# A change to a kernel

A Trainium2 kernel in raw Bass. Each change is traced through the code before it is run; then its result is given, and at the end why.

## The inputs

From the reference program:

~~~python
kernel_name = 'mk_vit_tower_cls_d2_tok_img1024_r4_653138'
~~~

The reference program's inputs, by name, type and shape:

~~~text
x: float32 [32, 3, 96, 96]
cls_tok: float32 [1, 1, 256]
L0_tok_cls_token: float32 [1, 1, 256]
L0_tok_cls_pos_embedding: float32 [1, 1, 256]
L0_tok_ln1_g: float32 [768]
L0_tok_ln1_b: float32 [768]
L0_tok_W: float32 [768, 256]
L0_tok_bias: float32 [256]
L0_tok_ln2_g: float32 [256]
L0_tok_ln2_b: float32 [256]
L0_attn_w_qkv: float32 [384, 256]
L0_attn_w_proj: float32 [256, 256]
L0_attn_q_gain: float32 [16]
L0_ffn_gate_w: float32 [8, 256]
L0_ffn_shared_gate: float32 [512, 256]
L0_ffn_shared_up: float32 [512, 256]
L0_ffn_shared_down: float32 [256, 512]
L0_ffn_r_gate: float32 [8, 512, 256]
L0_ffn_r_up: float32 [8, 512, 256]
L0_ffn_r_down: float32 [8, 256, 512]
L1_attn_wq: float32 [256, 256]
L1_attn_bq: float32 [256]
L1_attn_wk: float32 [256, 256]
L1_attn_bk: float32 [256]
L1_attn_wv: float32 [256, 256]
L1_attn_bv: float32 [256]
L1_attn_wo: float32 [256, 256]
L1_attn_bo: float32 [256]
L1_ffn_qweights: int32 [6, 256, 256]
L1_ffn_scales: float32 [6, 256, 16]
L1_ffn_biases: float32 [6, 256]
L1_ffn_lora_a: float32 [6, 32, 256]
L1_ffn_lora_b: float32 [6, 256, 32]
L1_ffn_ln_gamma: float32 [3, 256]
L1_ffn_ln_beta: float32 [3, 256]
~~~

## The kernel

This version passes the check below. Parts that the changes do not touch are left out, as marked.

~~~python
from contextlib import ExitStack
import numpy as np
import concourse.bass as bass
from concourse import mybir
ALU = mybir.AluOpType
ACT = mybir.ActivationFunctionType
AX = mybir.AxisListType
F32 = mybir.dt.float32
BF16 = mybir.dt.bfloat16
I32 = mybir.dt.int32
U32 = mybir.dt.uint32
P = 128
IMAGES = 32
GRID = 6
PATCHES = GRID * GRID
SEQ = PATCHES + 2
D = 256
KD = D // P
PATCH_DIM = 3 * 16 * 16
KP = PATCH_DIM // P
TOKENS = SEQ * IMAGES
NT = (TOKENS + P - 1) // P
PATCH_TILES = PATCHES * IMAGES // P
PADDED = NT * P
POS_TILE = P // IMAGES
HEADS, KV_HEADS, HD = 16, 4, 16
# ... lines 27 to 32 left out
EXPERTS = 8
EXPERT_COLS = 2 * KD * F + KF * D
SLOT_TILES = (PADDED - EXPERTS) // P + EXPERTS
FFN_BLOCKS = 3
LORA = 32
ROUND = 1.5 * 2.0 ** 23
LN_EPS = 1e-5
F32_EPS = float(np.finfo(np.float32).eps)
def constants():
# ... lines 42 to 56 left out
    ident = np.eye(P)
    upper = (np.arange(P)[:, None] < np.arange(P)[None]).astype(np.float32)
    ones = np.ones((P, P))
    half = np.arange(P) // KEYPAD
    den = np.concatenate([np.repeat((half == i)[:, None], HD, 1) for i in range(2)], 1)
    left8 = np.tile(EXPERTS - np.arange(EXPERTS), (P, 1))
    below = np.tile((np.arange(EXPERTS)[None, :] < np.arange(EXPERTS)[:, None]).reshape(1, -1), (P, 1))
# ... lines 64 to 70 stand in the diff
        cols.append(a)
        where[name] = (at, a.shape[1])
        at += a.shape[1]
    c["tables"] = np.concatenate(cols, 1)
    s = seq[::IMAGES][:SEQ]
# ... lines 76 to 83 left out
class Signal:
    CREDIT = 2
    def __init__(self, nc, ctx, name, after=None, count=0):
        self.sem = after.sem if after else ctx.enter_context(nc.semaphore(name))
        self.start = after.start + count if after else self.CREDIT
    def done(self, tile):
        return tile + 1 + self.start
    def free(self, tile, depth=2):
        return tile + 1 + self.start - depth
class Transfers:
    def __init__(self, nc, ctx, name):
        self.sem = ctx.enter_context(nc.semaphore(name))
    def done(self, n):
        return 16 * n + 32
class Load:
    def __init__(self, nc, ctx, name, transfers):
        self.sem, self.all = ctx.enter_context(nc.semaphore("loaded_" + name)), 16 * transfers
class Steps:
    def __init__(self, nc, ctx, name):
        self.sem = ctx.enter_context(nc.semaphore(name))
        self.base, self.k, self.total, self.looping = 0, 0, 0, False
    def loop(self, first, steps):
        self.total += self.k
        self.first, self.steps, self.k, self.looping = first, steps, 0, True
    def turn(self, j):
        if self.looping:
            self.base, self.k = self.total + (j - self.first) * self.steps, 0
    def close(self, turns):
        assert self.k == self.steps, (self.k, self.steps)
        self.total += turns * self.steps
        self.base, self.k, self.looping = self.total, 0, False
    def one(self):
        self.k += 1
        return 1
    def sofar(self):
        return self.base + self.k
def tower(nc, ins, out):
    ctx = ExitStack()
    with ctx:
        def sb(name, shape, dt=F32):
            return ctx.enter_context(nc.sbuf_tensor(name, shape, dt))
# ... lines 125 to 134 stand in the diff
            transfers.append(s)
            return s
        def signal(name, after=None, count=0):
            s = Signal(nc, ctx, name, after, count)
            if after is None:
                signals.append(s)
            return s
        def view(region, at, *shape):
            n = int(np.prod(shape))
            letters = "abcd"[:len(shape)]
            ap = region[:, at:at + n]
            if len(shape) == 1:
                return ap
            return ap.rearrange(f"p ({' '.join(letters)}) -> p {' '.join(letters)}", **dict(zip(letters, shape)))
        psum = ctx.enter_context(nc.psum_tensor("psum", [P, 8, 512], F32))
        tab = sb("tab", [P, TABLES["tables"].shape[1]])
        def table(name):
            a, n = WHERE[name]
            return tab[:, a:a + n]
        rot = table("rot").rearrange("p (t c d) -> p t c d", t=NT, c=2)
        ident, upper, ones = table("ident"), table("upper"), table("ones")
        den_ones, left8 = table("den"), table("left8")
# ... lines 157 to 162 stand in the diff
        ownb = sb("ownb", [P, 8 * IMAGES], BF16)
        identb = sb("identb", [P, P], BF16)
        h = sb("h", [P, NT, D])
        hst = sb("hst", [P, NT, 2])
        rstd = sb("rstd", [P, NT])
        var_eps = sb("var_eps", [P, NT])
        minus_half = sb("minus_half", [P, 32])
        bn6 = sb("bn6", [P, 2, 2, 6])
        hst6 = sb("hst6", [P, NT, 6])
        gate = sb("gate", [P, 1])
        zeros = sb("zeros", [P, D])
        front = sb("front", [P, PATCH_TILES * PATCH_DIM + PATCH_TILES * D + KP * D])
# ... lines 175 to 183 left out
        ring = sb("ring", [P, 5632])
# ... lines 185 to 188 left out
        moved = view(front, 0, NT, D)
# ... lines 190 to 340 left out
        rstd_ready = [signal(f"rstd_ready{i}") for i in range(5)]
        def rows_ready(dve, step, n):
            dve.wait_ge(step.sem, step.sofar())
            nc.vector.memset(gate[:, :], 0.0)
            for t in range(NT):
                nc.vector.bn_aggr(hst[:, t, :], hst6[:, t, :]).then_inc(step.sem, step.one())
            dve.wait_ge(step.sem, step.sofar())
            nc.vector.tensor_scalar(var_eps[:, :], hst[:, :, 1], LN_EPS, None, ALU.add).then_inc(hst_ready[n].sem, 1)
        def rows_rstd(pool, n):
            pool.wait_ge(hst_ready[n].sem, hst_ready[n].done(0))
            nc.gpsimd.tensor_tensor(rstd[:, :], var_eps[:, :], minus_half[:, 0:NT], ALU.pow).then_inc(rstd_ready[n].sem, 1)
# ... lines 352 to 411 left out
            def turn(j, us):
                n = len(us)
                pool.wait_ge(tok_stats.sem, tok_stats.done(j))
                nc.gpsimd.tensor_tensor(tok_rstd[:, 0:n], tok_var[:, 0:n], minus_half[:, 0:n], ALU.pow).then_inc(tok_rstd_ready.sem, 1)
                pool.wait_ge(tok_stats2.sem, tok_stats2.done(j))
                nc.gpsimd.tensor_tensor(tok_rstd2[:, 0:n], tok_var2[:, 0:n], minus_half[:, 0:n], ALU.pow).then_inc(tok_rstd2_ready.sem, 1)
# ... lines 418 to 443 left out
            def turn(j, us):
                for u in us:
                    t = 2 * j + u
                    act.wait_ge(tok_turned.sem, tok_turned.done(t))
                    act.wait_ge(tok_projected.sem, tok_projected.free(t))
                    nc.scalar.copy(tok_xT[u][:, 0:4, :], psum[:, 2 * u, :])
                    nc.scalar.copy(tok_xT[u][:, 4:KP, :], psum[:, 2 * u + 1, 0:2 * P]).then_inc(tok_xT_ready.sem, 1)
# ... lines 451 to 532 left out
    minus_half[:, 0:1].rearrange("p (a o) -> p a o", o=1).to_broadcast((P, 2, HK)), ALU.pow).then_inc(qkv_rs_ready.sem, 1)
# ... lines 534 to 765 left out
        MOE_CHUNKS = [(a, min(2 * P, TOKENS - a)) for a in range(0, TOKENS, 2 * P)]
        MOE_EARLY = 3
        SHARED_EARLY = 2 * MOE_EARLY
        GROUPS = 2 * len(MOE_CHUNKS) + SLOT_TILES
# ... lines 770 to 794 left out
        moe_normed, moe_turned, moe_xT_ready = Count("moe_normed"), Count("moe_turned"), Count("moe_xT_ready")
        moe_logits, moe_top_ready, moe_tanh = Count("moe_logits"), Count("moe_top_ready"), Count("moe_tanh")
        moe_score_ready, moe_scaled = Count("moe_score_ready"), Count("moe_scaled")
        upto_ready, ranked, slots_ready = Count("upto_ready"), Count("ranked"), Count("slots_ready")
        experts_of_ready = Count("experts_of_ready")
        gate_done, up_done, silu_done, hidden_done = Count("gate_done"), Count("up_done"), Count("silu_done"), Count("hidden_done")
        sh_down, sh_added = Count("sh_down"), Count("sh_added")
        sl_turned, sl_xT_ready = Count("sl_turned"), Count("sl_xT_ready")
        sl_hidden_turned, sl_hT_ready = Count("sl_hidden_turned"), Count("sl_hT_ready")
        sl_down, sl_y_ready = Count("sl_down"), Count("sl_y_ready")
        rows_moved = sem("rows_moved")
        rows_back = [sem(f"rows_back{c}") for c in range(NT // 2)]
# ... lines 807 to 822 left out
        def moe_vector(dve, step):
# ... lines 824 to 904 left out
            for g in range(GROUPS + 1):
# ... lines 906 to 909 left out
                if g >= 1 and slot_step(g - 1) is not None:
                    t = slot_step(g - 1)
                    dve.wait_ge(sl_down.sem, sl_down.done(t))
                    if t >= 2:
                        dve.wait_ge(slot_out[t % 2], 16 * (t // 2))
                    nc.vector.tensor_copy(sl_y[t % 2], psum[:, 2, 0:D]).then_inc(sl_y_ready.sem, 1)
                if g >= 1 and shared_step(g - 1) is not None and shared_step(g - 1)[1] == 1:
# ... lines 917 to 930 stand in the diff
            pool.wait_ge(zeroed.sem, zeroed.all)
            for t in range(NT):
                pool.wait_ge(moe_scaled.sem, moe_scaled.done(t))
                nc.gpsimd.indirect_dma_start(xs_dram, bass.IndirectOffsetOnAxis(ap=slot_of[:, t:t + 1], axis=0),
                                             moved[:, t, :], None).then_inc(rows_moved, 16)
            pool.wait_ge(rows_moved, 16 * NT)
            pool.wait_ge(slot_out[0], 16 * ((SLOT_TILES + 1) // 2))
# ... lines 938 to 954 left out
            sp.dma_start(l1_bias[:, :], ins["l1_bias"]).then_inc(l_l1.sem, 16)
# ... lines 956 to 960 left out
            sp.dma_start(ffn_q, ins["ffn_q"]).then_inc(l_ffn.sem, 16)
            sp.dma_start(ffn_s, ins["ffn_s"]).then_inc(l_ffn.sem, 16)
# ... lines 963 to 1126 left out
        l1_wT = front[:, 8192:9216].bitcast(BF16).rearrange("p (k d) -> p k d", k=KD)
        l1_bias = sb("l1_bias", [P, 6])
# ... lines 1129 to 1133 left out
        ffn_q = view(experts, 0, 3072).bitcast(I32)
        ffn_s = view(experts, 3072, 3072)
        ffn_w = view(experts, 3072, 2 * FFN_BLOCKS, KD, D)
        l1_x = view(experts, 6144, NT, D)
        l1_f = view(experts, 8704, 6, PADDED)
        l1_s = view(experts, 16384, NT, HEADS * IMAGES)
        l1_xT = experts[:, 21504:22784].bitcast(BF16).rearrange("p (k n) -> p k n", k=KD)
        l1_o = view(front, 3840, NT, D)
        small = sb("small", [P, 48])
        w_amax = sb("w_amax", [P, 8])
        w_s = sb("w_s", [P, 8])
        w_inv = sb("w_inv", [P, 8])
        b_s = sb("b_s", [P, 6])
        b_inv = sb("b_inv", [P, 6])
        b_off = sb("b_off", [P, 6])
        peak_in = sb("peak_in", [P, 3])
        peak_row = sb("peak_row", [P, 1])
        peak_diag = sb("peak_diag", [P, 3])
        peaks = sb("peaks", [P, 3])
        tile_peak = sb("tile_peak", [P, NT])
# ... lines 1154 to 1157 left out
        l1_w_ready = signal("l1_w_ready")
        peak_cand = signal("peak_cand")
# ... lines 1160 to 1166 stand in the diff
            nc.vector.tensor_reduce(peak_row[0:n, :], psum[0:n, 7, 0:P], AX.X, ALU.max).then_inc(step.sem, step.one())
            dve.wait_ge(step.sem, step.sofar())
            nc.vector.tensor_scalar(peak_diag[0:n, 0:n], ident[0:n, 0:n], peak_row[0:n, 0:1], None, ALU.mult).then_inc(peak_diag_ready.sem, 1)
            dve.wait_ge(peak_spread.sem, peak_spread.done(i))
            nc.vector.tensor_copy(peaks[:, 0:n], psum[:, 7, 0:n]).then_inc(step.sem, step.one())
            dve.wait_ge(step.sem, step.sofar())
        def peak_tensor(pe, which, n):
            i = BINS[which]
            pe.wait_ge(peak_cand.sem, peak_cand.done(i))
            nc.tensor.transpose(psum[0:n, 7, 0:P], peak_in[:, 0:n], ident).then_inc(peak_turned.sem, 1)
            pe.wait_ge(peak_diag_ready.sem, peak_diag_ready.done(i))
            nc.tensor.matmul(psum[:, 7, 0:n], ones[0:n, :], peak_diag[0:n, 0:n], start=True, stop=True).then_inc(peak_spread.sem, 1)
# ... lines 1179 to 1205 left out
        def l1_weights_tensor(pe, t):
# ... lines 1207 to 1210 left out
            if i == 0:
                pe.wait_ge(sh_added.sem, sh_added.done(MOE_EARLY - 1))
            else:
                pe.wait_ge(l1_w_ready.sem, l1_w_ready.done(i - 1))
            bank = psum[:, 3, :].bitcast(BF16)
            for k in range(KD):
# ... lines 1217 to 1357 stand in the diff
        sm_v = [sm(1, u) for u in range(2)]
        sm_r = [sm(2, u) for u in range(2)]
# ... lines 1360 to 1372 left out
        sm_whole = signal("sm_whole")
        sm_power = signal("sm_power")
# ... lines 1375 to 1381 stand in the diff
        def by_head(ap):
            return ap.rearrange("p (g n) -> p g n", g=HEADS)
# ... lines 1384 to 1390 stand in the diff
            nc.vector.memset(pow_b[:, :], 127.0 * 2.0 ** 23).then_inc(step.sem, step.one())
            nc.vector.reciprocal(small[:, 24:25], peaks[:, 0:1]).then_inc(step.sem, step.one())
            nc.vector.tensor_tensor(small[:, 25:26], small[:, 9:10], small[:, 10:11], ALU.mult).then_inc(step.sem, step.one())
            dve.wait_ge(step.sem, step.sofar())
            nc.vector.tensor_scalar(kq, small[:, 24:25], 127.0, None, ALU.mult).then_inc(step.sem, step.one())
            nc.vector.scalar_tensor_tensor(aw_s, peaks[:, 0:1], HD ** -0.5 / 127.0, small[:, 25:26], ALU.mult, ALU.mult).then_inc(step.sem, step.one())
# ... lines 1397 to 1483 left out
        def l1_softmax_scalar(act):
            act.wait_ge(sm_scale_ready.sem, sm_scale_ready.done(0))
            with act.Fori(0, NT // 2) as j:
# ... lines 1487 to 1496 left out
                for u in range(2):
                    act.wait_ge(sm_poly.sem, sm_poly.done(2 * j + u))
                    nc.scalar.activation(sm_z[u], sm_z[u], ACT.Relu, bias=cq_i).then_inc(sm_relu.sem, 1)
        pv_f = [view(ring, u * N1, N1) for u in range(2)]
        pv_b = [view(ring, 1024 + u * N1 // 2, N1 // 2).bitcast(BF16) for u in range(2)]
        pv_t = [view(ring, 1536 + u * N1 // 2, N1 // 2).bitcast(BF16) for u in range(2)]
        pv_v = [view(ring, 2048 + u * P, P).bitcast(BF16).rearrange("p (c n) -> p c n", c=KD) for u in range(2)]
# ... lines 1504 to 1514 stand in the diff
            nc.vector.reciprocal(small[:, 44:45], peaks[:, 0:1]).then_inc(step.sem, step.one())
            nc.vector.scalar_tensor_tensor(ps_vs, peaks[:, 0:1], 1.0 / (128.0 * 127.0), small[:, 11:12], ALU.mult, ALU.mult).then_inc(step.sem, step.one())
            dve.wait_ge(step.sem, step.sofar())
            nc.vector.tensor_scalar(k_inv, small[:, 44:45], 127.0, None, ALU.mult).then_inc(pv_scale_ready.sem, 1)
            step.loop(0, 2)
            with dve.Fori(0, NT // 2) as j:
                step.turn(j)
# ... lines 1522 to 1559 left out
            peak_tensor(pe, "probs", 1)
# ... lines 1561 to 1649 left out
        def l1_out_tensor(pe):
# ... lines 1651 to 1654 left out
            with pe.Fori(0, NT // 2) as j:
                for u in range(2):
# ... lines 1657 to 1659 left out
                    for k in range(KD):
                        tr = nc.tensor.transpose(psum[:, 4 + u, :].bitcast(BF16)[:, k * P:(k + 1) * P], o_b[u][:, k * P:(k + 1) * P], identb[:, :])
# ... lines 1662 to 1669 left out
        B = FFN_BLOCKS
# ... lines 1671 to 1674 left out
        ffn_xT = view(experts, 16384, KD, PADDED)
# ... lines 1676 to 1680 left out
        ffn_mean = sb("ffn_mean", [P, B])
# ... lines 1682 to 1696 stand in the diff
            a, n = FFN_CHUNKS[c]
# ... lines 1698 to 1704 stand in the diff
                    if n >= 2:
                        pe.wait_ge(lora_stored.sem, lora_stored.done(n - 2))
                    nc.tensor.matmul(psum[:, 5 + n % 2, 0:D], lora_a[0:LORA, i, k * P:(k + 1) * P], lora_b[0:LORA, i, :], start=True, stop=False)
                    nc.tensor.matmul(psum[:, 5 + n % 2, 0:D], ident, ffn_w[:, i, k, :], start=False, stop=True).then_inc(lora_added.sem, 1)
            pe.wait_ge(l_ffn_cols.sem, l_ffn_cols.all)
            pe.wait_ge(lora_stored.sem, lora_stored.done(2 * B * KD - 1))
            for c in range(KD):
                tr = nc.tensor.transpose(psum[:, 5, c * 4 * B:(c + 1) * 4 * B], ffn_in[:, c * P:(c + 1) * P], ident[0:4 * B, 0:4 * B])
            tr.then_inc(ffn_cols_turned.sem, 1)
            pe.wait_ge(ffn_cols_ready.sem, ffn_cols_ready.done(0))
            nc.tensor.matmul(psum[:, 6, 0:4 * B * KD], ones, ffn_cols[:, :, :], start=True, stop=True).then_inc(ffn_cols_summed.sem, 1)
        def lora_scalar(act):
            for i in range(2 * B):
                for k in range(KD):
                    n = KD * i + k
                    act.wait_ge(lora_added.sem, lora_added.done(n))
                    total = lora_sum[:, i // 2, k:k + 1] if i % 2 == 0 else None
# ... lines 1722 to 1724 left out
            act.wait_ge(lora_stored.sem, lora_stored.done(2 * B * KD - 1))
            nc.scalar.mul(lora_mean[:, :, :], lora_sum[:, :, :], -1.0 / D).then_inc(lora_meaned.sem, 1)
            act.wait_ge(lora_meaned.sem, lora_meaned.done(0))
            for b in range(B):
                for k in range(KD):
                    nc.scalar.activation(ffn_w[:, 2 * b, k, :], ffn_w[:, 2 * b, k, :], ACT.Identity, bias=lora_mean[:, b, k:k + 1]).then_inc(ffn_w_ready.sem, 1)
# ... lines 1731 to 1739 stand in the diff
            nc.vector.tensor_reduce(ffn_mean[:, :], sums, AX.X, ALU.add).then_inc(step.sem, step.one())
            dve.wait_ge(step.sem, step.sofar())
            nc.vector.scalar_tensor_tensor(ffn_first_b[:, :, :], ffn_mean[:, :].rearrange("p (b o) -> p b o", o=1).to_broadcast((P, B, KD)),
                                           -1.0 / D, ffn_cols[:, 0:2 * B:2, :], ALU.mult, ALU.add).then_inc(ffn_bias_ready.sem, 1)
        def ffn_vector(dve, step):
            dve.wait_ge(rstd_ready[3].sem, rstd_ready[3].done(0))
# ... lines 1746 to 1820 left out
            def summed(n):
                pe.wait_ge(ffn_squared.sem, ffn_squared.done(n))
                if n >= 2:
                    pe.wait_ge(ffn_var_ready.sem, ffn_var_ready.done(n - 2))
                for u in range(2):
                    for k in range(KD):
                        mm = nc.tensor.matmul(psum[:, 2 + n % 2, u:u + 1], ffn_sq[n % 2][:, k, u * P:(u + 1) * P], ones[:, 0:1],
                                              start=(k == 0), stop=(k == KD - 1))
                mm.then_inc(ffn_summed.sem, 1)
# ... lines 1830 to 1931 left out
        def _(pool):
            setup_pool(pool)
            tok_pool(pool)
            qkv_pool(pool)
# ... lines 1936 to 1942 stand in the diff
        @block.scalar
        def _(act):
            tok_scalar(act)
            qkv_scalar(act)
# ... lines 1947 to 1955 stand in the diff
            ffn_scalar(act)
        @block.tensor
        def _(pe):
            setup_tensor(pe)
            tok_tensor(pe)
            qkv_tensor(pe)
# ... lines 1962 to 1970 stand in the diff
        @block.vector
        def _(dve):
            step = Steps(nc, ctx, "vector_steps")
            setup_vector(dve, step)
            tok_vector(dve, step)
            qkv_vector(dve, step)
# ... lines 1977 to 1982 stand in the diff
            l1_softmax_vector(dve, step)
# ... lines 1984 to 2033 left out
~~~

## The check

Each version is built for the chip and then run in the instruction-level simulator with its race detector on. The run must end, and the outputs must be finite and agree with the reference within bounds. A version can fail by a data race, a semaphore race, a deadlock, NaN or inf, wrong values, a read of memory that it has not written, or a refusal by the build. The simulator fills memory that was never written with NaN and refuses most reads of bytes that still belong to an earlier tile. The race detector takes semaphore waits and drains, with what follows from them, as order. Queue order serves between TensorE's matmuls and transposes, except in the row-tile case below; on another engine it does not order a compute instruction's write after an earlier compute instruction's read, whatever the distance. It also counts as data races, when nothing orders them, two engines on one PSUM bank and 32-partition quadrant, reads included; two matmuls from different row tiles of one tiling mode into one bank and quadrant; and two Pool instructions in which different Q7 cores both read or both write the same 16 partitions, the cores being counted from each operand's start partition. A wait on an engine's compute instruction covers its earlier compute instructions. Most reads of SBUF or PSUM bytes last written under another tensor's name are refused, padding included.

## Change 1, to the kernel above

~~~diff
--- before.py
+++ after.py
@@ -64,7 +64,8 @@
     slots = np.tile(np.arange(SLOT_TILES), (P, 1))
     parts = [("rot", rot), ("ident", ident), ("upper", upper), ("ones", ones), ("den", den), ("left8", left8),
              ("below", below), ("slots", slots),
-             ("kv_own", np.arange(P)[:, None] // 32 == np.arange(KV_HEADS)[None])]
+             ("kv_own", np.arange(P)[:, None] // 32 == np.arange(KV_HEADS)[None]),
+             ("odd_even", np.arange(P)[:, None] // HD % 2 == np.arange(2)[None])]
     at, cols, where = 0, [], {}
     for name, a in parts:
         a = a.astype(np.float32)
@@ -125,10 +126,11 @@
         def sem(name):
             return ctx.enter_context(nc.semaphore(name))
         class Count:
-            def __init__(self, name):
-                self.sem = ctx.enter_context(nc.semaphore(name))
+            def __init__(self, name, after=None, total=0):
+                self.sem = after.sem if after else ctx.enter_context(nc.semaphore(name))
+                self.start = after.start + total if after else 0
             def done(self, n):
-                return n + 1
+                return self.start + n + 1
         signals, transfers = [], []
         def transfer(name):
             s = Transfers(nc, ctx, name)
@@ -157,6 +159,7 @@
         below = table("below").rearrange("p (e f) -> p e f", e=EXPERTS)
         slot_ids = table("slots")
         kv_own = table("kv_own")
+        odd_even = table("odd_even")
         maskf = sb("maskf", [P, 4 * SEQ])
         maskb = sb("maskb", [P, 4 * SEQ], BF16)
         ownf = sb("ownf", [P, 8 * IMAGES])
@@ -917,14 +920,6 @@
                     shared_added(shared_step(g - 1)[0])
                 if g < GROUPS and slot_step(g) is not None:
                     l1_weights_vector(dve, step, slot_step(g))
-            for c in range(NT // 2):
-                dve.wait_ge(rows_back[c], 32)
-                dve.wait_ge(sh_added.sem, sh_added.done(c))
-                nc.vector.tensor_tensor(h[:, 2 * c:2 * c + 2, :], h[:, 2 * c:2 * c + 2, :], moved[:, 2 * c:2 * c + 2, :], ALU.add).then_inc(step.sem, step.one())
-                dve.wait_ge(step.sem, step.sofar())
-                for u in range(2):
-                    nc.vector.bn_stats(hst6[:, 2 * c + u, :], h[:, 2 * c + u, :]).then_inc(step.sem, step.one())
-            rows_ready(dve, step, 2)
         def moe_pool(pool):
             rows_rstd(pool, 1)
             pool.wait_ge(slots_ready.sem, slots_ready.done(0))
@@ -1160,7 +1155,7 @@
         peak_turned = signal("peak_turned")
         peak_diag_ready = signal("peak_diag_ready")
         peak_spread = signal("peak_spread")
-        BINS = {"x": 0, "qkv": 1, "scores": 2, "probs": 3, "out": 4}
+        BINS = {"x": 0, "qk": 1, "v": 2, "scores": 3, "probs": 4, "out": 5}
         def peak(dve, step, which, n):
             i = BINS[which]
             dve.wait_ge(peak_turned.sem, peak_turned.done(i))
@@ -1217,141 +1212,187 @@
                 for c in range(2):
                     tr = nc.tensor.transpose(bank[:, k * D + c * P:k * D + c * P + P], l1_wi[i][:, c, k * P:(k + 1) * P], identb[:, :])
             tr.then_inc(l1_w_turned.sem, 1)
-        l1_xb = [view(ring, u * P, P).bitcast(BF16) for u in range(2)]
-        l1_x_ready = signal("l1_x_ready")
-        l1_x_turned = signal("l1_x_turned")
-        l1_xT_ready = signal("l1_xT_ready")
-        l1_projected = signal("l1_projected")
-        l1_f_ready = signal("l1_f_ready")
-        b_off_ready = signal("b_off_ready")
-        CHUNKS = [(0, 512), (512, 512), (1024, 256)]
+        XBANK = [0, 1, 2, 6, 4]
+        l1_xq = [view(ring, u * 2 * D, KD, 2 * P) for u in range(2)]
+        l1_qb = front[:, 0:1280].bitcast(BF16).rearrange("p (c n) -> p c n", c=KD)
+        l1_kb = front[:, 1280:3840].bitcast(BF16).rearrange("p (c h n) -> p c h n", c=KD, h=2)
+        x_cand = sb("x_cand", [P, NT // 2])
+        f_cand = sb("f_cand", [P, 3, 6])
+        neg_mr = sb("neg_mr", [P, NT])
+        round_b = sb("round_b", [P, 1])
+        row_var, row_rstd, row_ready = Count("row_var"), Count("row_rstd"), Count("row_ready")
+        l1_x_done, l1_x_turned = Count("l1_x_done"), Count("l1_x_turned")
+        x_inv_ready, b_off_ready = Count("x_inv_ready"), Count("b_off_ready")
+        l1_xq_ready, l1_xT_ready = Count("l1_xq_ready"), Count("l1_xT_ready")
+        l1_projected, l1_f_ready = Count("l1_projected"), Count("l1_f_ready")
+        qk_inv_ready, qk_biased, qk_ready = Count("qk_inv_ready"), Count("qk_biased"), Count("qk_ready")
+        l1_scored, l1_s_ready, l1_s_peaked = Count("l1_scored"), Count("l1_s_ready"), Count("l1_s_peaked")
+        CHUNKS = [(0, 512), (512, 512), (1024, TOKENS - 1024)]
+        PIECES = [(m, a, n) for a, n in CHUNKS for m in range(4)] + [(m, a, n) for a, n in CHUNKS for m in (4, 5)]
+        PIECE_BANKS = [5, 3, 0, 1, 2, 6, 4]
+        HALVES = [(0, 640), (640, TOKENS - 640)]
         x_s, q_s, aw_s, x0, bq_i, cq_i = (small[:, i:i + 1] for i in range(6))
+        def l1_rows_vector(dve, step):
+            nc.vector.memset(round_b[:, :], ROUND)
+            def summed(c):
+                dve.wait_ge(rows_back[c], 32)
+                dve.wait_ge(sh_added.sem, sh_added.done(c))
+                nc.vector.tensor_tensor(h[:, 2 * c:2 * c + 2, :], h[:, 2 * c:2 * c + 2, :], moved[:, 2 * c:2 * c + 2, :], ALU.add).then_inc(step.sem, step.one())
+                dve.wait_ge(step.sem, step.sofar())
+                for t in (2 * c, 2 * c + 1):
+                    nc.vector.bn_stats(hst6[:, t, :], h[:, t, :]).then_inc(step.sem, step.one())
+                dve.wait_ge(step.sem, step.sofar())
+                nc.vector.memset(gate[:, :], 0.0)
+                for t in (2 * c, 2 * c + 1):
+                    nc.vector.bn_aggr(hst[:, t, :], hst6[:, t, :]).then_inc(step.sem, step.one())
+                dve.wait_ge(step.sem, step.sofar())
+                nc.vector.tensor_scalar(var_eps[:, 2 * c:2 * c + 2], hst[:, 2 * c:2 * c + 2, 1], LN_EPS, None, ALU.add).then_inc(row_var.sem, 1)
+            def centred(c):
+                dve.wait_ge(row_rstd.sem, row_rstd.done(c))
+                nc.vector.scalar_tensor_tensor(neg_mr[:, 2 * c:2 * c + 2], hst[:, 2 * c:2 * c + 2, 0], -1.0, rstd[:, 2 * c:2 * c + 2],
+                                               ALU.mult, ALU.mult).then_inc(row_ready.sem, 1)
+            def peaked(c):
+                dve.wait_ge(l1_x_done.sem, l1_x_done.done(2 * c + 1))
+                nc.vector.tensor_reduce(x_cand[:, c:c + 1], l1_x[:, 2 * c:2 * c + 2, :], AX.XY, ALU.max, apply_absolute_value=True).then_inc(step.sem, step.one())
+            for c in range(NT // 2):
+                summed(c)
+                if c >= 2:
+                    centred(c - 2)
+                if c >= 3:
+                    peaked(c - 3)
+            centred(3)
+            peaked(2)
+            centred(4)
+            peaked(3)
+            peaked(4)
+            nc.vector.memset(l1_qb[:, :, TOKENS:PADDED], 0.0)
+            nc.vector.memset(l1_kb[:, :, :, TOKENS:PADDED], 0.0)
+            dve.wait_ge(step.sem, step.sofar())
+            nc.vector.tensor_reduce(peak_in[:, 0:1], x_cand[:, :], AX.X, ALU.max).then_inc(peak_cand.sem, 1)
+            peak(dve, step, "x", 1)
+        def l1_rows_pool(pool):
+            for c in range(NT // 2):
+                pool.wait_ge(row_var.sem, row_var.done(c))
+                nc.gpsimd.tensor_tensor(rstd[:, 2 * c:2 * c + 2], var_eps[:, 2 * c:2 * c + 2], minus_half[:, 0:2], ALU.pow).then_inc(row_rstd.sem, 1)
+        def l1_rows_scalar(act):
+            for c in range(NT // 2):
+                act.wait_ge(row_ready.sem, row_ready.done(c))
+                for t in (2 * c, 2 * c + 1):
+                    nc.scalar.activation(l1_x[:, t, :], h[:, t, :], ACT.Identity, bias=neg_mr[:, t:t + 1], scale=rstd[:, t:t + 1]).then_inc(l1_x_done.sem, 1)
+        def l1_rows_tensor(pe):
+            for c in range(NT // 2):
+                pe.wait_ge(l1_x_done.sem, l1_x_done.done(2 * c + 1))
+                for u in range(2):
+                    for k in range(KD):
+                        tr = nc.tensor.transpose(psum[:, XBANK[c], k * 2 * P + u * P:k * 2 * P + (u + 1) * P], l1_x[:, 2 * c + u, k * P:(k + 1) * P], ident)
+                tr.then_inc(l1_x_turned.sem, 1)
+            peak_tensor(pe, "x", 1)
         def l1_project_vector(dve, step):
-            dve.wait_ge(rstd_ready[2].sem, rstd_ready[2].done(0))
+            nc.vector.tensor_scalar(x_s, peaks[:, 0:1], 1.0 / 127.0, None, ALU.mult).then_inc(step.sem, step.one())
+            dve.wait_ge(step.sem, step.sofar())
+            nc.vector.reciprocal(small[:, 8:9], x_s).then_inc(x_inv_ready.sem, 1)
+            nc.vector.tensor_scalar(b_s[:, :], w_s[:, 0:6], x_s, None, ALU.mult).then_inc(step.sem, step.one())
+            dve.wait_ge(step.sem, step.sofar())
+            nc.vector.reciprocal(b_inv[:, :], b_s[:, :]).then_inc(step.sem, step.one())
+            dve.wait_ge(step.sem, step.sofar())
+            nc.vector.tensor_tensor(b_off[:, :], l1_bias[:, :], b_inv[:, :], ALU.mult).then_inc(step.sem, step.one())
+            dve.wait_ge(step.sem, step.sofar())
+            nc.vector.tensor_scalar(b_off[:, :], b_off[:, :], ROUND, ROUND, ALU.add, ALU.subtract).then_inc(step.sem, step.one())
+            dve.wait_ge(step.sem, step.sofar())
+            nc.vector.tensor_tensor(b_off[:, :], b_off[:, :], b_s[:, :], ALU.mult).then_inc(b_off_ready.sem, 1)
+            for c in range(NT // 2):
+                dve.wait_ge(l1_xq_ready.sem, l1_xq_ready.done(c))
+                nc.vector.tensor_scalar(l1_xT[:, :, c * 2 * P:(c + 1) * 2 * P], l1_xq[c % 2], ROUND, None, ALU.subtract).then_inc(l1_xT_ready.sem, 1)
+            def peaked(i):
+                m, a, n = PIECES[i]
+                dve.wait_ge(l1_f_ready.sem, l1_f_ready.done(i))
+                j = 2 * (a // 512) + m % 2
+                nc.vector.tensor_reduce(f_cand[:, m // 2, j:j + 1], l1_f[:, m, a:a + n], AX.X, ALU.max, apply_absolute_value=True).then_inc(step.sem, step.one())
+            for i in range(12):
+                peaked(i)
+            dve.wait_ge(step.sem, step.sofar())
+            nc.vector.tensor_reduce(peak_in[:, 0:2], f_cand[:, 0:2, :], AX.X, ALU.max).then_inc(peak_cand.sem, 1)
+            peak(dve, step, "qk", 2)
+            nc.vector.tensor_scalar(small[:, 9:11], peaks[:, 0:2], 1.0 / 127.0, None, ALU.mult).then_inc(step.sem, step.one())
+            dve.wait_ge(step.sem, step.sofar())
+            nc.vector.reciprocal(small[:, 12:14], small[:, 9:11]).then_inc(qk_inv_ready.sem, 1)
+            for i, (a, n) in enumerate(HALVES):
+                dve.wait_ge(qk_biased.sem, qk_biased.done(2 * i + 1))
+                for m in range(2):
+                    nc.vector.tensor_scalar(l1_kb[:, :, m, a:a + n], l1_f[:, 2:4, a:a + n], ROUND, odd_even[:, m:m + 1], ALU.subtract, ALU.mult)
+                nc.vector.tensor_scalar(l1_qb[:, :, a:a + n], l1_f[:, 0:2, a:a + n], ROUND, None, ALU.subtract).then_inc(qk_ready.sem, 1)
+            for i in range(12, 18):
+                peaked(i)
+            dve.wait_ge(step.sem, step.sofar())
+            nc.vector.tensor_reduce(peak_in[:, 0:1], f_cand[:, 2:3, :], AX.XY, ALU.max).then_inc(peak_cand.sem, 1)
+            peak(dve, step, "v", 1)
+            nc.vector.tensor_scalar(small[:, 11:12], peaks[:, 0:1], 1.0 / 127.0, None, ALU.mult).then_inc(step.sem, step.one())
+            dve.wait_ge(step.sem, step.sofar())
+            nc.vector.reciprocal(small[:, 14:15], small[:, 11:12]).then_inc(step.sem, step.one())
+            dve.wait_ge(step.sem, step.sofar())
+            nc.vector.tensor_scalar(l1_f[:, 4:6, 0:TOKENS], l1_f[:, 4:6, 0:TOKENS], small[:, 14:15], ROUND, ALU.mult, ALU.add).then_inc(step.sem, step.one())
+            nc.vector.memset(l1_f[:, 4:6, TOKENS:PADDED], ROUND).then_inc(step.sem, step.one())
+            dve.wait_ge(step.sem, step.sofar())
+        def l1_project_scalar(act):
+            act.wait_ge(x_inv_ready.sem, x_inv_ready.done(0))
+            for c in range(NT // 2):
+                act.wait_ge(l1_x_turned.sem, l1_x_turned.done(c))
+                if c >= 2:
+                    act.wait_ge(l1_xT_ready.sem, l1_xT_ready.done(c - 2))
+                nc.scalar.activation(l1_xq[c % 2], psum[:, XBANK[c], :].rearrange("p (k n) -> p k n", k=KD), ACT.Identity,
+                                     bias=round_b[:, :], scale=small[:, 8:9]).then_inc(l1_xq_ready.sem, 1)
+            act.wait_ge(b_off_ready.sem, b_off_ready.done(0))
+            for i, (m, a, n) in enumerate(PIECES):
+                act.wait_ge(l1_projected.sem, l1_projected.done(i))
+                nc.scalar.activation(l1_f[:, m, a:a + n], psum[:, PIECE_BANKS[i % 7], 0:n], ACT.Identity,
+                                     bias=b_off[:, m:m + 1], scale=b_s[:, m:m + 1]).then_inc(l1_f_ready.sem, 1)
+            act.wait_ge(qk_inv_ready.sem, qk_inv_ready.done(0))
+            for a, n in HALVES:
+                for m in (1, 0):
+                    nc.scalar.activation(l1_f[:, 2 * m:2 * m + 2, a:a + n], l1_f[:, 2 * m:2 * m + 2, a:a + n], ACT.Identity,
+                                         bias=round_b[:, :], scale=small[:, 12 + m:13 + m]).then_inc(qk_biased.sem, 1)
+        def l1_project_tensor(pe):
+            pe.wait_ge(l1_w_ready.sem, l1_w_ready.done(3))
+            pe.wait_ge(l1_xq_ready.sem, l1_xq_ready.done(NT // 2 - 1))
+            for i, (m, a, n) in enumerate(PIECES):
+                pe.wait_ge(l1_xT_ready.sem, l1_xT_ready.done(min((a + 511) // (2 * P), NT // 2 - 1)))
+                if i >= 7:
+                    pe.wait_ge(l1_f_ready.sem, l1_f_ready.done(i - 7))
+                for k in range(KD):
+                    mm = nc.tensor.matmul(psum[:, PIECE_BANKS[i % 7], 0:n], l1_wT[:, k, m * P:(m + 1) * P], l1_xT[:, k, a:a + n], start=(k == 0), stop=(k == KD - 1))
+                mm.then_inc(l1_projected.sem, 1)
+            peak_tensor(pe, "qk", 2)
+            peak_tensor(pe, "v", 1)
+        def score_banks(t):
+            return psum[:, 4 * (t % 2):4 * (t % 2) + 4, 0:P]
+        def l1_score_vector(dve, step):
             for t in range(NT):
-                nc.vector.tensor_scalar(l1_x[:, t, :], h[:, t, :], hst[:, t, 0:1], rstd[:, t:t + 1], ALU.subtract, ALU.mult).then_inc(step.sem, step.one())
-            dve.wait_ge(step.sem, step.sofar())
-            nc.vector.tensor_reduce(peak_in[:, 0:1], l1_x, AX.XY, ALU.max, apply_absolute_value=True).then_inc(peak_cand.sem, 1)
-            peak(dve, step, "x", 1)
-            nc.vector.tensor_scalar(x_s, peaks[:, 0:1], 1.0 / 127.0, None, ALU.mult).then_inc(step.sem, step.one())
-            dve.wait_ge(step.sem, step.sofar())
-            nc.vector.reciprocal(small[:, 8:9], x_s).then_inc(step.sem, step.one())
-            nc.vector.tensor_scalar(b_s[:, :], w_s[:, 0:6], x_s, None, ALU.mult).then_inc(step.sem, step.one())
-            dve.wait_ge(step.sem, step.sofar())
-            nc.vector.tensor_scalar(l1_x, l1_x, small[:, 8:9], ROUND, ALU.mult, ALU.add).then_inc(step.sem, step.one())
-            nc.vector.reciprocal(b_inv[:, :], b_s[:, :]).then_inc(step.sem, step.one())
-            dve.wait_ge(step.sem, step.sofar())
-            nc.vector.tensor_tensor(b_off[:, :], l1_bias[:, :], b_inv[:, :], ALU.mult).then_inc(step.sem, step.one())
-            dve.wait_ge(step.sem, step.sofar())
-            nc.vector.tensor_scalar(b_off[:, :], b_off[:, :], ROUND, ROUND, ALU.add, ALU.subtract).then_inc(step.sem, step.one())
-            dve.wait_ge(step.sem, step.sofar())
-            nc.vector.tensor_tensor(b_off[:, :], b_off[:, :], b_s[:, :], ALU.mult).then_inc(b_off_ready.sem, 1)
-            with dve.Fori(0, NT // 2) as j:
-                for u in range(2):
-                    t = 2 * j + u
-                    dve.wait_ge(l1_x_turned.sem, l1_x_turned.free(t))
-                    nc.vector.tensor_scalar(l1_xb[u], l1_x[:, t, :], ROUND, None, ALU.subtract).then_inc(l1_x_ready.sem, 1)
-            dve.wait_ge(l1_f_ready.sem, l1_f_ready.done(17))
-            for c in range(3):
-                r = nc.vector.tensor_reduce(peak_in[:, c:c + 1], l1_f[:, 2 * c:2 * c + 2, 0:TOKENS], AX.XY, ALU.max, apply_absolute_value=True)
-            r.then_inc(peak_cand.sem, 1)
-            peak(dve, step, "qkv", 3)
-            nc.vector.tensor_scalar(small[:, 9:12], peaks[:, 0:3], 1.0 / 127.0, None, ALU.mult).then_inc(step.sem, step.one())
-            dve.wait_ge(step.sem, step.sofar())
-            nc.vector.reciprocal(small[:, 12:15], small[:, 9:12]).then_inc(step.sem, step.one())
-            dve.wait_ge(step.sem, step.sofar())
-            for c in range(3):
-                nc.vector.tensor_scalar(l1_f[:, 2 * c:2 * c + 2, :], l1_f[:, 2 * c:2 * c + 2, :], small[:, 12 + c:13 + c], ROUND, ALU.mult, ALU.add).then_inc(step.sem, step.one())
-            dve.wait_ge(step.sem, step.sofar())
-            nc.vector.memset(l1_f[:, :, TOKENS:PADDED], ROUND).then_inc(step.sem, step.one())
-            dve.wait_ge(step.sem, step.sofar())
-        def l1_project_tensor(pe):
-            peak_tensor(pe, "x", 1)
-            pe.wait_ge(l1_w_ready.sem, l1_w_ready.done(3))
-            with pe.Fori(0, NT // 2) as j:
-                for u in range(2):
-                    t = 2 * j + u
-                    pe.wait_ge(l1_x_ready.sem, l1_x_ready.done(t))
-                    pe.wait_ge(l1_xT_ready.sem, l1_xT_ready.free(t))
-                    for k in range(KD):
-                        tr = nc.tensor.transpose(psum[:, 4 + u, :].bitcast(BF16)[:, k * P:(k + 1) * P], l1_xb[u][:, k * P:(k + 1) * P], identb[:, :])
-                    tr.then_inc(l1_x_turned.sem, 1)
-            pe.wait_ge(l1_xT_ready.sem, l1_xT_ready.done(NT - 1))
-            i = 0
-            for m in range(6):
-                for a, n in CHUNKS:
-                    if i >= 4:
-                        pe.wait_ge(l1_f_ready.sem, l1_f_ready.done(i - 4))
-                    for k in range(KD):
-                        mm = nc.tensor.matmul(psum[:, i % 4, 0:n], l1_wT[:, k, m * P:(m + 1) * P], l1_xT[:, k, a:a + n], start=(k == 0), stop=(k == KD - 1))
-                    mm.then_inc(l1_projected.sem, 1)
-                    i += 1
-            peak_tensor(pe, "qkv", 3)
-        def l1_project_scalar(act):
-            with act.Fori(0, NT // 2) as j:
-                for u in range(2):
-                    t = 2 * j + u
-                    act.wait_ge(l1_x_turned.sem, l1_x_turned.done(t))
-                    nc.scalar.copy(l1_xT[:, :, bass.ds(t * P, P)],
-                                   psum[:, 4 + u, :].bitcast(BF16)[:, 0:D].rearrange("p (k c) -> p k c", k=KD)).then_inc(l1_xT_ready.sem, 1)
-            act.wait_ge(b_off_ready.sem, b_off_ready.done(0))
-            i = 0
-            for m in range(6):
-                for a, n in CHUNKS:
-                    act.wait_ge(l1_projected.sem, l1_projected.done(i))
-                    nc.scalar.activation(l1_f[:, m, a:a + n], psum[:, i % 4, 0:n], ACT.Identity,
-                                         bias=b_off[:, m:m + 1], scale=b_s[:, m:m + 1]).then_inc(l1_f_ready.sem, 1)
-                    i += 1
-        l1_q = [view(ring, u * P, P).bitcast(BF16).rearrange("p (c n) -> p c n", c=KD) for u in range(2)]
-        l1_kt = [view(ring, 256 + u * P, P).bitcast(BF16).rearrange("p (c n) -> p c n", c=KD) for u in range(2)]
-        l1_kb = [view(ring, 512 + u * 1024, 1024).bitcast(BF16).rearrange("p (c s g n) -> p c s g n", c=KD, s=POS_TILE, g=8) for u in range(2)]
-        l1_staged = signal("l1_staged")
-        l1_scored = signal("l1_scored", after=l1_projected, count=18)
-        l1_s_ready = signal("l1_s_ready")
-        def l1_score_vector(dve, step):
-            step.loop(0, 2)
-            with dve.Fori(0, NT // 2) as j:
-                step.turn(j)
-                for u in range(2):
-                    t = 2 * j + u
-                    dve.wait_ge(l1_scored.sem, l1_scored.free(t))
-                    dve.wait_ge(l1_staged.sem, l1_staged.free(t))
-                    nc.vector.tensor_scalar(l1_q[u], l1_f[:, 0:2, bass.ds(t * P, P)], ROUND, None, ALU.subtract)
-                    nc.vector.tensor_scalar(l1_kt[u], l1_f[:, 2:4, bass.ds(t * P, P)], ROUND, None, ALU.subtract).then_inc(step.sem, step.one())
-                    dve.wait_ge(step.sem, step.sofar())
-                    for c in range(KD):
-                        w = nc.vector.tensor_tensor(
-                            l1_kb[u][:, c],
-                            l1_kt[u][:, c, :].rearrange("p (s o n) -> p s o n", s=POS_TILE, o=1).to_broadcast((P, POS_TILE, 8, IMAGES)),
-                            ownb[:, :].rearrange("p (o g n) -> p o g n", o=1, g=8).to_broadcast((P, POS_TILE, 8, IMAGES)), ALU.mult)
-                    w.then_inc(l1_staged.sem, 1)
-                for u in range(2):
-                    t = 2 * j + u
-                    dve.wait_ge(l1_s_ready.sem, l1_s_ready.done(t))
-                    nc.vector.tensor_reduce(tile_peak[:, bass.ds(t, 1)], l1_s[:, t, :], AX.X, ALU.max, apply_absolute_value=True)
-            step.close(NT // 2)
-            nc.vector.memset(gate[:, :], 0.0).then_inc(step.sem, step.one())
-            dve.wait_ge(step.sem, step.sofar())
+                dve.wait_ge(l1_scored.sem, l1_scored.done(t))
+                nc.vector.tensor_reduce(tile_peak[:, t:t + 1], score_banks(t), AX.XY, ALU.max, apply_absolute_value=True).then_inc(l1_s_peaked.sem, 1)
+            dve.wait_ge(l1_s_peaked.sem, l1_s_peaked.done(NT - 1))
             nc.vector.tensor_reduce(peak_in[:, 0:1], tile_peak[:, :], AX.X, ALU.max).then_inc(peak_cand.sem, 1)
             peak(dve, step, "scores", 1)
         def l1_score_tensor(pe):
-            with pe.Fori(0, NT // 2) as j:
-                for u in range(2):
-                    t = 2 * j + u
-                    pe.wait_ge(l1_staged.sem, l1_staged.done(t))
-                    pe.wait_ge(l1_s_ready.sem, l1_s_ready.free(t))
+            pe.wait_ge(l1_f_ready.sem, l1_f_ready.done(17))
+            for t in range(NT):
+                pe.wait_ge(qk_ready.sem, qk_ready.done(t // 5))
+                if t >= 2:
+                    pe.wait_ge(l1_s_ready.sem, l1_s_ready.done(t - 2))
+                    pe.wait_ge(l1_s_peaked.sem, l1_s_peaked.done(t - 2))
+                for c in range(KD):
                     for s in range(POS_TILE):
-                        for c in range(KD):
-                            mm = nc.tensor.matmul(psum[32 * s:32 * s + 32, u, c * 256:(c + 1) * 256],
-                                                  l1_q[u][:, c, 32 * s:32 * s + 32], l1_kb[u][:, c, s], start=True, stop=True)
-                    mm.then_inc(l1_scored.sem, 1)
+                        a = t * P + 32 * s
+                        for r in range(4):
+                            rows_r = slice(32 * r, 32 * r + 32)
+                            mm = nc.tensor.matmul(psum[32 * s:32 * s + 32, 4 * (t % 2) + r, c * 64:(c + 1) * 64],
+                                                  l1_qb[rows_r, c, a:a + 32], l1_kb[rows_r, c, :, a:a + 32], start=True, stop=True)
+                mm.then_inc(l1_scored.sem, 1)
             peak_tensor(pe, "scores", 1)
         def l1_score_scalar(act):
-            with act.Fori(0, NT // 2) as j:
-                for u in range(2):
-                    t = 2 * j + u
-                    act.wait_ge(l1_scored.sem, l1_scored.done(t))
-                    nc.scalar.copy(l1_s[:, t, :], psum[:, u, :]).then_inc(l1_s_ready.sem, 1)
+            for t in range(NT):
+                act.wait_ge(l1_scored.sem, l1_scored.done(t))
+                nc.scalar.copy(l1_s[:, t, :].rearrange("p (c r x) -> p r c x", c=KD, r=4),
+                               score_banks(t).rearrange("p r (c x) -> p r c x", c=KD)).then_inc(l1_s_ready.sem, 1)
         N1 = HEADS * IMAGES
         sm = lambda i, u: view(ring, (2 * i + u) * N1, N1)
         sm_a = [sm(0, u) for u in range(2)]
@@ -1375,7 +1416,6 @@
         sm_done = signal("sm_done")
         sm_scale_ready = signal("sm_scale_ready")
         kq, x0_inv, x0_add, x30, x0_neg, k_e, rs_aw = (small[:, i:i + 1] for i in range(16, 23))
-        round_b = sb("round_b", [P, 1])
         pow_b = sb("pow_b", [P, 1])
         C0 = 0.35815147
         consts3 = sb("consts3", [P, 3])
@@ -1384,7 +1424,6 @@
         def over_keys(ap):
             return ap.rearrange("p (g o) -> p g o", o=1).to_broadcast((P, HEADS, IMAGES))
         def l1_softmax_vector(dve, step):
-            nc.vector.memset(round_b[:, :], ROUND)
             nc.vector.memset(consts3[:, 0:1], -0.6931)
             nc.vector.memset(consts3[:, 1:2], 0.96963238 / C0)
             nc.vector.memset(consts3[:, 2:3], 1.0 / C0)
@@ -1504,11 +1543,11 @@
         pv_vt = [view(ring, 2304 + u * P, P).bitcast(BF16) for u in range(2)]
         pv_scale_ready = signal("pv_scale_ready")
         pv_quant = signal("pv_quant", after=sm_quant, count=NT)
-        pv_v_staged = signal("pv_v_staged", after=l1_x_ready, count=NT)
-        pv_v_turned = signal("pv_v_turned", after=l1_x_turned, count=NT)
-        pv_v_ready = signal("pv_v_ready", after=l1_xT_ready, count=NT)
+        pv_v_staged = signal("pv_v_staged")
+        pv_v_turned = signal("pv_v_turned")
+        pv_v_ready = signal("pv_v_ready")
         pv_p_ready = signal("pv_p_ready")
-        pv_multiplied = signal("pv_multiplied", after=l1_scored, count=NT)
+        pv_multiplied = signal("pv_multiplied")
         pv_o_ready = signal("pv_o_ready")
         k_inv, ps_vs, a_s, a_inv = (small[:, i:i + 1] for i in (40, 41, 42, 43))
         def l1_pv_vector(dve, step):
@@ -1682,15 +1721,18 @@
         ffn_first_b = sb("ffn_first_b", [P, B, KD])
         lora_sum = sb("lora_sum", [P, B, KD])
         lora_mean = sb("lora_mean", [P, B, KD])
-        ffn_dequant, ffn_scaled = Count("ffn_dequant"), Count("ffn_scaled")
-        lora_added, lora_stored, lora_meaned = Count("lora_added"), Count("lora_stored"), Count("lora_meaned")
-        ffn_w_ready = Count("ffn_w_ready")
-        ffn_cols_turned, ffn_cols_ready = Count("ffn_cols_turned"), Count("ffn_cols_ready")
-        ffn_cols_summed, ffn_bias_ready = Count("ffn_cols_summed"), Count("ffn_bias_ready")
-        ffn_entered, ffn_turned, ffn_xT_ready = Count("ffn_entered"), Count("ffn_turned"), Count("ffn_xT_ready")
-        ffn_first, ffn_squared, ffn_summed = Count("ffn_first"), Count("ffn_squared"), Count("ffn_summed")
-        ffn_var_ready, ffn_rs_ready, ffn_spread = Count("ffn_var_ready"), Count("ffn_rs_ready"), Count("ffn_spread")
-        ffn_normed, ffn_gelu, ffn_second, ffn_added = Count("ffn_normed"), Count("ffn_gelu"), Count("ffn_second"), Count("ffn_added")
+        ffn_dequant, ffn_scaled = Count("ffn_dequant", moe_normed, NT), Count("ffn_scaled", moe_turned, NT)
+        lora_added, lora_stored = Count("lora_added", moe_xT_ready, NT), Count("lora_stored", moe_scaled, NT)
+        lora_meaned, ffn_w_ready = Count("lora_meaned", moe_tanh, 1), Count("ffn_w_ready", moe_logits, NT)
+        ffn_cols_turned, ffn_cols_ready = Count("ffn_cols_turned", moe_top_ready, 1), Count("ffn_cols_ready", moe_score_ready, 1)
+        ffn_cols_summed, ffn_bias_ready = Count("ffn_cols_summed", ranked, 1), Count("ffn_bias_ready", upto_ready, 1)
+        ffn_entered, ffn_turned = Count("ffn_entered", sl_turned, SLOT_TILES), Count("ffn_turned", sl_xT_ready, SLOT_TILES)
+        ffn_xT_ready = Count("ffn_xT_ready", sl_hidden_turned, SLOT_TILES)
+        ffn_first, ffn_squared = Count("ffn_first", gate_done, GROUPS), Count("ffn_squared", silu_done, GROUPS)
+        ffn_summed, ffn_var_ready = Count("ffn_summed", up_done, GROUPS), Count("ffn_var_ready", hidden_done, GROUPS)
+        ffn_rs_ready, ffn_spread = Count("ffn_rs_ready", sl_hT_ready, SLOT_TILES), Count("ffn_spread", sl_down, SLOT_TILES)
+        ffn_normed, ffn_gelu = Count("ffn_normed", sl_y_ready, SLOT_TILES), Count("ffn_gelu", sh_down, NT // 2)
+        ffn_second, ffn_added = Count("ffn_second", sh_added, NT // 2), Count("ffn_added")
         ffn_rest_ready = Count("ffn_rest_ready")
         out_stored = sem("out_stored")
         def tiles_of_chunk(c):
@@ -1698,7 +1740,7 @@
             return [(a // P + u, min(P, n - u * P)) for u in range(2)]
         def lora_tensor(pe):
             pe.wait_ge(l_lora.sem, l_lora.all)
-            pe.wait_ge(ffn_scaled.sem, ffn_scaled.done(0))
+            pe.wait_ge(ffn_scaled.sem, ffn_scaled.done(2 * B - 1))
             for i in range(2 * B):
                 for k in range(KD):
                     n = KD * i + k
@@ -1731,9 +1773,13 @@
         def lora_pool(pool):
             pool.wait_ge(l_ffn.sem, l_ffn.all)
             ffn_f = view(experts, 0, 3072)
-            nc.gpsimd.tensor_scalar(ffn_f, ffn_q, 1.0 / 7.5, -1.0, ALU.mult, ALU.add).then_inc(ffn_dequant.sem, 1)
-            pool.wait_ge(ffn_dequant.sem, ffn_dequant.done(0))
-            nc.gpsimd.tensor_tensor(ffn_s, ffn_s, ffn_f, ALU.mult).then_inc(ffn_scaled.sem, 1)
+            for i in range(2 * B):
+                w = slice(i * KD * D, (i + 1) * KD * D)
+                nc.gpsimd.tensor_scalar(ffn_f[:, w], ffn_q[:, w], 1.0 / 7.5, -1.0, ALU.mult, ALU.add).then_inc(ffn_dequant.sem, 1)
+            pool.wait_ge(ffn_dequant.sem, ffn_dequant.done(2 * B - 1))
+            for i in range(2 * B):
+                w = slice(i * KD * D, (i + 1) * KD * D)
+                nc.gpsimd.tensor_tensor(ffn_s[:, w], ffn_s[:, w], ffn_f[:, w], ALU.mult).then_inc(ffn_scaled.sem, 1)
         def lora_vector(dve, step):
             dve.wait_ge(ffn_cols_summed.sem, ffn_cols_summed.done(0))
             sums = psum[:, 6, 0:4 * B * KD].rearrange("p (m c) -> p m c", c=KD)[:, 0:2 * B:2, :]
@@ -1936,7 +1982,7 @@
             att_pool(pool)
             out_pool(pool)
             moe_pool(pool)
-            rows_rstd(pool, 2)
+            l1_rows_pool(pool)
             lora_pool(pool)
             l1_softmax_pool(pool)
             ffn_pool(pool)
@@ -1947,9 +1993,10 @@
             att_scalar(act)
             out_scalar(act)
             moe_scalar(act)
-            lora_scalar(act)
+            l1_rows_scalar(act)
             l1_project_scalar(act)
             l1_score_scalar(act)
+            lora_scalar(act)
             l1_softmax_scalar(act)
             l1_pv_scalar(act)
             l1_out_scalar(act)
@@ -1962,9 +2009,10 @@
             att_tensor(pe)
             out_tensor(pe)
             moe_tensor(pe)
-            lora_tensor(pe)
+            l1_rows_tensor(pe)
             l1_project_tensor(pe)
             l1_score_tensor(pe)
+            lora_tensor(pe)
             l1_pv_tensor(pe)
             l1_out_tensor(pe)
             ffn_tensor(pe)
@@ -1977,6 +2025,7 @@
             att_vector(dve, step)
             out_vector(dve, step)
             moe_vector(dve, step)
+            l1_rows_vector(dve, step)
             l1_project_vector(dve, step)
             l1_score_vector(dve, step)
             lora_vector(dve, step)
~~~

### Trace

1. Hunks in order.
 - Constants and table: column block `odd_even`, [128,2].
 - `Count` gains `after`/`total`, so a semaphore can be reused with an offset.
 - `moe_vector` loses the final sum of `moved` into `h`, the statistics and `rows_ready(…, 2)`.
 - `BINS`: "qkv" splits into "qk" and "v", six bins; peaks use PSUM bank 7.
 - Projection: new `l1_rows_*`; fp32 transposes into `XBANK` 0,1,2,6,4; pieces in banks 5,3,0,1,2,6,4; `l1_qb`, `l1_kb` in `front`.
 - Scores: row-tiled matmuls into banks 4*(t%2)+r, copied by ScalarE and reduced by VectorE.
 - Softmax: the memset of `round_b` moves earlier. The pv signals get their own semaphores.
 - FFN counts reuse the MoE semaphores. `lora_pool` works in six pieces. The lora phase moves after the scores on ScalarE and TensorE.

2. Row phase. `summed(0)` waits `rows_back[0]` at 32 and `sh_added.done(0)`, adds, takes statistics with step waits between, and increments `row_var` to 1. Pool waits 1, makes `rstd[:, 0:2]`, `row_rstd` 1. VectorE reaches `centred(0)` after `summed(2)`; `row_ready` 1; ScalarE writes `l1_x` tiles 0 and 1, `l1_x_done` 2; TensorE waits `done(1)` = 2. Middle trip c=2: `centred(2)` follows `summed(4)`. Last: `centred(4)` then `peaked(4)`, needing `l1_x_done.done(9)` = 10, which ScalarE reaches from `row_ready` 5. No wait looks forward on its own queue, so no cycle.

3. Do the `XBANK` transposes meet readers left from the MoE phase, such as `psum[:, 2, 0:D]`? TensorE waits on `l1_x_done`, a ScalarE increment after all of `moe_scalar`, itself behind `row_ready`, a VectorE increment after all of `moe_vector`. A wait on an engine's compute instruction covers its earlier compute instructions. This closes at `act.wait_ge(row_ready.sem, row_ready.done(c))`. Each transpose group is 2×256 = 512 fp32, one bank.

4. Is `round_b` written before ScalarE reads it? VectorE's memset opens `l1_rows_vector`, and ScalarE's first use stands behind `x_inv_ready`, a later VectorE increment. That closes. `l1_qb` is 1280 words = 2×1280 bf16, and `l1_kb` 2560 words = 2×2×1280; both overlie `moved` (0 to 2560). The last read of `moved` increments `step` and is waited on before the statistics, so the memsets are ordered behind it.

5. Projection pieces. 18 pieces rotate over seven banks; piece 0 (bank 5) waits `l1_xq_ready.done(4)` = 5, so every `XBANK` reader is done; piece 7 waits `l1_f_ready.done(0)`; piece 17 waits `done(10)` = 11. `f_cand` column j = 2*(a//512)+m%2 takes 0 to 5 for each pair, so all entries are written before the reduction. The in-place ScalarE scaling of `l1_f` stands behind `qk_inv_ready`, after VectorE's peak reads. Bank 7 is kept for peaks here. This part holds.

6. Score writes. For t=0, row tiles r=0..3 write banks 0..3; each row tile has its own bank, s picks the quadrant, and c the columns 0:64 or 64:128. Two row tiles never share a bank within one t. At t=2 the same r returns to the same bank. The row-tile question closes there.

7. Does the bank 7 write at t=1 clear the "v" peak? At t=1, r=3 the bank is 4*1+3 = 7. Waits before it: `l1_f_ready.done(17)` (ScalarE) and `qk_ready.done(1 // 5)` = 1; the `t >= 2` waits do not apply. On VectorE both `qk_ready` increments come before the "v" peak. That peak ends with `dve.wait_ge(peak_spread.sem, …)` and then `nc.vector.tensor_copy(peaks[:, 0:n], psum[:, 7, 0:n])`. TensorE issues the spread matmul and then walks into t=0 and t=1 with nothing to wait for on that copy. So the matmul into `psum[32*s:…, 7, 0:64]` overwrites column 0, which the copy reads, and nothing orders the two. This is a data race on bank 7.

8. Are the two readers of each score tile apart? ScalarE: `act.wait_ge(l1_scored.sem, l1_scored.done(t))`, then a copy of `score_banks(t)`. VectorE: `dve.wait_ge(l1_scored.sem, l1_scored.done(t))`, then a `tensor_reduce` of the same `score_banks(t)`. For t=0 both wait for 1 and both read banks 0 to 3, all quadrants. VectorE does not wait on `l1_s_ready`, and ScalarE does not wait on `l1_s_peaked`. The Trainium skill's PSUM page states that ScalarE reading with VectorE reading on one bank and quadrant raises the collision too, and the check counts such reads as a race. Before the change VectorE read the SBUF copy `l1_s[:, t, :]` after `l1_s_ready`, so this pair is new and occurs on all ten tiles.

9. The end of the scores. `peak_tensor(pe, "scores", 1)` waits on `peak_cand`, which covers VectorE's tile 9 read but not ScalarE's copy of tile 9 from banks 4 to 7. The transpose into bank 7 is therefore unordered with that copy. `lora_tensor` then writes bank 5 after `ffn_scaled` and `l_lora` only, still without `l1_s_ready.done(9)`. Same class.

10. Counts and lora. `ffn_scaled.done(2 * B - 1)` asks for offset plus 6, and the pool makes six increments; `ffn_dequant` likewise. `moe_normed`'s total NT against its increments lies in omitted lines, so it is not settled here. `pv_multiplied` and the pv_v signals lose an `after` whose source is now a `Count` or gone, which is consistent.

11. Operands. The `odd_even` scalar is a [P,1] fp32 slice; bf16 outputs go to SBUF; the score moving operand is 2×32 = 64 columns. The pool pieces are SBUF only. No refusal appears in the printed lines.

12. Weighing. Step 8 is certain on every schedule, since no semaphore separates the two PSUM reads for any tile. Steps 7 and 9 add unordered bank reuse. No earlier deadlock, NaN source or refusal was found. The forecast is a data race, a PSUM bank conflict first.

Verdict before the run: it fails with a data race (chance of passing: 4 in 100).

### Result

The version failed with a data race.

~~~text
PsumBankConflict: PSUM bank conflict (core 0): DVE READ(psum) and the earlier PE WRITE(psum) both use PSUM bank 7, partitions 0-31, and nothing orders them: the earlier instruction is PE instruction #1355 and engine DVE is only synchronized with PE instructions through #1319.
Prior Instruction I-3446 :  PE Matmult out=[dt.float32@psum_set+3584:[[4096, 32], [1, 64]]] in=[dt.bfloat16@front_set+2067072:[[21504, 32], [1280, 2], [1, 32]], dt.bfloat16@front_set+2064512:[[21504, 32], [1, 32]]] start_tensor_calc=True stop_tensor_calc=True tile_size=(32, 32) tile_position=(96, 0) 
Current Instruction I-5350 : DVE TensorCopy wait:S[peak_spread]>=5 out=[dt.float32@peaks_set:[[3, 128], [1, 1]]] in=[dt.float32@psum_set+3584:[[4096, 128], [1, 1]]]  update:S[vector_steps]++1
~~~

## Trying a fix

Step 7 found this race: `peak_spread>=5` is `done(2)`, the "v" peak, and PE #1355 is the r=3 score write at t=1. One repair is to order that write after the copy. Steps 8 and 9 describe sibling gaps on the score banks, mended by ordering VectorE behind `l1_s_ready`.

~~~diff
--- before.py
+++ after.py
@@ -1368,5 +1368,5 @@
         def l1_score_vector(dve, step):
             for t in range(NT):
-                dve.wait_ge(l1_scored.sem, l1_scored.done(t))
+                dve.wait_ge(l1_s_ready.sem, l1_s_ready.done(t))
                 nc.vector.tensor_reduce(tile_peak[:, t:t + 1], score_banks(t), AX.XY, ALU.max, apply_absolute_value=True).then_inc(l1_s_peaked.sem, 1)
             dve.wait_ge(l1_s_peaked.sem, l1_s_peaked.done(NT - 1))
@@ -1377,4 +1377,6 @@
             for t in range(NT):
                 pe.wait_ge(qk_ready.sem, qk_ready.done(t // 5))
+                if t == 1:
+                    pe.wait_ge(l1_s_peaked.sem, l1_s_peaked.done(0))
                 if t >= 2:
                     pe.wait_ge(l1_s_ready.sem, l1_s_ready.done(t - 2))
~~~

`l1_s_peaked` at 1 follows the "v" copy in VectorE's queue, and tile 0 needs only banks 0 to 3, so the new wait closes bank 7 without a cycle. VectorE's reads now follow ScalarE's, and `peak_cand` covers the last copy before the peak transpose and lora writes. No count changes. The remaining risk is a hidden fault in the reused `Count` totals, or in left-out lines of the lora and pv phases. Chance of passing: 77 in 100.

The patched version passed the check.

The pass confirms that the two waits together leave no race the check finds; neither was run alone, and the patched version was not run on a chip. It cures the fault with slightly more order than bank 7 needs: tile 1's matmuls also wait for both reads of tile 0. That the two readers of a tile no longer overlap is not excess, since both read the same banks and quadrants. A `qk_ready` increment after the "v" copy could order bank 7 without the wait for tile 0.

## Why change 1 failed

The deciding rule is the check's: one bank and quadrant, two engines, unordered. The Trainium skill's PSUM page says such an overlap raises `PSUM_COLLISION`, and the matmul also overwrites column 0 that the copy wants, so a chip is exposed; the timing was not run. Before the change the scores used banks 0 and 1, and `l1_staged` followed the "qkv" peak.

The trace in hindsight. The forecast of a data race was right. Step 7 decided it: it names the exact pair, t=1, r=3, bank 7 against the "v" copy. Step 12 ranked step 8 ahead as certain, whereas the pair reported is step 7's; no run shows step 8's pair reported. Step 8's two readers of `score_banks(t)` do stand unordered in the printed lines, and the patched version lacks that fault: VectorE reads the banks after `l1_s_ready`. Step 9's gap is closed there too, since `peak_cand` then follows `l1_s_ready.done(9)`, which covers ScalarE's last copy before the bank 7 transpose and before `lora_tensor`. Step 10 left the `moe_normed` total open on omitted lines; the patched version keeps that count and passed.

To carry over. When work is moved onto a PSUM bank that another phase uses as scratch, find the last reader of each scratch use and check that some wait of the new writer follows that reader, not merely an earlier increment by the same engine.
